# A change to a kernel

A Trainium2 kernel in Tile. Each change is traced through the code before it is run; then its result is given, and at the end why.

## The inputs

From the reference program:

~~~python
kernel_name = 'mk_adj_resnorm_d2_adj_256_068f74'
~~~

The reference program's inputs, by name, type and shape:

~~~text
x: float32 [2708, 256]
adj: float32 [2708, 2708]
L0_gnn_W1: float32 [64, 256]
L0_gnn_W2: float32 [64, 64]
L0_gnn_W3: float32 [64, 256]
L0_gnn_U1: float32 [2, 256, 256]
L0_gnn_U2: float32 [2, 256, 256]
L0_gnn_ln_g: float32 [256]
L0_gnn_ln_b: float32 [256]
L1_gnn_W: float32 [4, 256, 64]
L1_gnn_a: float32 [4, 128, 1]
~~~

## The kernel

This version passes the check below. Parts that the changes do not touch are left out, as marked.

~~~python
from contextlib import ExitStack
import concourse.bass as bass
import concourse.tile as tile
from concourse import mybir
from concourse.masks import make_identity
from concourse._compat import with_exitstack
F32 = mybir.dt.float32
BF16 = mybir.dt.bfloat16
I32 = mybir.dt.int32
AF = mybir.ActivationFunctionType
ALU = mybir.AluOpType
AX = mybir.AxisListType
PSUM = bass.MemoryType.PSUM
P = 128
# ... lines 15 to 17 left out
CHUNK = 512
CHUNKS_0, SORTED_0 = 16, 56
CHUNKS_1, SORTED_1 = 28, 48
SEGS = 7
GUESS = (-15.51493, 1.904322, -0.01908268)
# ... lines 23 to 31 stand in the diff
    ctx: ExitStack,
    tc: tile.TileContext,
    x: bass.AP,
    adj: bass.AP,
    adjT: bass.AP,
    w1T: bass.AP,
    w2T: bass.AP,
    w3T: bass.AP,
    u1T: bass.AP,
    u2T: bass.AP,
    ln_g: bass.AP,
    ln_b: bass.AP,
    gat_w: bass.AP,
    gat_a: bass.AP,
    out: bass.AP,
):
    nc = tc.nc
    N, D = x.shape
    DA = w1T.shape[1]
    STEPS = u1T.shape[0]
    H, _, FO = gat_w.shape
    DC = D // P
    NT = (N + P - 1) // P
    rows = [P] * 16 + [110] * 6
    assert sum(rows) == N and len(rows) == NT
# ... lines 57 to 62 stand in the diff
            groups[-1].append(t)
        else:
            groups.append([t])
    assert STEPS == 2 and DC == 2 and DA == 64 and H * FO == D
    const = ctx.enter_context(tc.tile_pool(name="const", bufs=1))
    small = ctx.enter_context(tc.tile_pool(name="small", bufs=4))
    def by_tile(dst, src, nt0=0, nt1=NT):
        t = nt0
        while t < nt1:
            u = t
            while u < nt1 and rows[u] == rows[t]:
                u += 1
            nc.sync.dma_start(
                dst[: rows[t], t - nt0 : u - nt0, :],
                src[off[t] : off[u]].rearrange("(t p) d -> p t d", p=rows[t]),
# ... lines 78 to 87 left out
    kept = ctx.enter_context(tc.tile_pool(name="kept", bufs=1, space=bass.MemoryType.DRAM))
# ... lines 89 to 97 left out
        for t0 in range(0, NT, step):
# ... lines 99 to 115 left out
        nc.scalar.activation(dst, src, AF.Copy, accum_out=sq)
        nc.gpsimd.tensor_scalar(nm, sq, -1.0 / D, None, op0=ALU.mult)
        yield
        nc.scalar.activation(dst, src, AF.Square, bias=nm, accum_out=sq)
# ... lines 120 to 123 left out
        nc.scalar.activation(dst, src, AF.Identity, scale=rs, bias=nb)
    def sources(t, pool, room, queue=nc.sync):
# ... lines 126 to 129 left out
        xT = pool.tile([P, DC, P], F32, name="xT")
# ... lines 131 to 158 left out
    GT = 8
    spans = [list(range(g, min(g + GT, NT))) for g in range(0, NT, GT)]
    GW = GT * rows[0]
# ... lines 162 to 166 left out
    line = const.tile([GT * H, P], F32, name="line")
    def share(g, tr):
# ... lines 169 to 174 left out
        nc.scalar.activation(line[:k, :m], tr[:k, 0, :m], AF.Exp, scale=1.0 - NEG_SLOPE)
# ... lines 176 to 183 left out
                    lines[2 * k + h].partition_broadcast(P),
                )
    first = list(range(GT, NT - LATE)) + list(range(GT)) + list(range(NT - LATE, NT))
# ... lines 187 to 193 stand in the diff
        nc.scalar.activation(bar, bar, AF.Square)
        if j in spans[g]:
            own = bar[:, off[j] - i0 : off[j + 1] - i0]
            nc.vector.tensor_tensor(own, own, ident[:k, :k], op=ALU.max)
# ... lines 198 to 204 stand in the diff
        grp = groups[n]
        tr = ps.tile([P, 4, P], F32, name="tr")
        for q, t in enumerate(grp):
            nc.tensor.transpose(
                tr[: rows[t], q, :m], e[:m, off[t] : off[t + 1]], ident[:m, :m]
            )
        eT = pool.tile([P, 4, P], F32, name="eT")
        k = rows[grp[0]]
        copy(eT[:k, : len(grp), :m], tr[:k, : len(grp), :m])
        return eT
    def weigh(acc, ahead, m, value, turn_next, between=None):
        for n, grp in enumerate(groups):
            eT, ahead = ahead, turn_next(n + 1)
            for q, t in enumerate(grp):
                nc.tensor.matmul(
                    acc, eT[: rows[t], q, :m], value(t),
                    start=(t == 0), stop=(t == NT - 1),
                )
            if between:
                between(n)
        return ahead
# ... lines 226 to 231 stand in the diff
            w2_sb = w0.tile([P, DA], F32, name="w2_sb")
            u_sb = w0.tile([P, STEPS, 2, DC, D], F32, name="u_sb")
            load_x(xe)
            nc.scalar.dma_start(w1_sb, w1T.rearrange("(c p) e -> p c e", p=P))
            nc.scalar.dma_start(w3_sb, w3T.rearrange("(c p) e -> p c e", p=P))
            for s in range(STEPS):
                nc.scalar.dma_start(w2_sb[s * DA : (s + 1) * DA, :], w2T)
            for s in range(STEPS):
                for k, u in enumerate((u1T, u2T)):
                    nc.scalar.dma_start(u_sb[:, s, k], u[s].rearrange("(c p) e -> p c e", p=P))
            NB = 24
            halves = w0.tile([P, NB], F32, name="halves")
            for k in range(NB):
                nc.gpsimd.memset(halves[:, k : k + 1], 2.0 ** (-k))
            keep = l0.enter_context(tc.tile_pool(name="keep", bufs=1))
            ep = l0.enter_context(tc.tile_pool(name="ep", bufs=2))
            wk = l0.enter_context(tc.tile_pool(name="wk", bufs=1))
            tpp = l0.enter_context(tc.tile_pool(name="tpp", bufs=4))
            adjp = l0.enter_context(tc.tile_pool(name="adjp", bufs=2))
            ps_lg = l0.enter_context(tc.tile_pool(name="ps_lg", bufs=2, space=PSUM))
            ps_tr = l0.enter_context(tc.tile_pool(name="ps_tr", bufs=2, space=PSUM))
            ps_ac = l0.enter_context(tc.tile_pool(name="ps_ac", bufs=2, space=PSUM))
# ... lines 254 to 259 left out
            def project(s, t, src):
                m = rows[t]
                lo, hi = s * DA, (s + 1) * DA
# ... lines 263 to 265 left out
                xT = rowp.tile([P, DC, P], F32, name="xT")
                nc.scalar.copy(xT[:, :, :m], tp[:, :, :m])
                pj = ps_sm.tile([P, 3, P], F32, name="sm")
                for n, w in enumerate((w1_sb, w3_sb)):
                    for c in range(DC):
                        nc.tensor.matmul(
                            pj[lo:hi, n, :m], w[:, c, :], xT[:, c, :m],
                            start=(c == 0), stop=(c == DC - 1),
                        )
                h1 = rowp.tile([P, P], F32, name="h1")
                nc.scalar.copy(h1[lo:hi, :m], pj[lo:hi, 0, :m])
                nc.scalar.copy(kT[lo:hi, off[t] : off[t + 1]], pj[lo:hi, 1, :m])
                nc.tensor.matmul(
                    pj[lo:hi, 2, :m], w2_sb[lo:hi, :], h1[lo:hi, :m], start=True, stop=True
                )
                nc.scalar.copy(qT[lo:hi, off[t] : off[t + 1]], pj[lo:hi, 2, :m])
            def scores(s, t):
                m = rows[t]
                lo, hi = s * DA, (s + 1) * DA
                e = ep.tile([P, N], F32, name="e")
                for c0, w in chunks:
                    lg = ps_lg.tile([P, CHUNK], F32, name="lg")
                    nc.tensor.matmul(
                        lg[:m, :w], qT[lo:hi, off[t] : off[t + 1]], kT[lo:hi, c0 : c0 + w],
# ... lines 290 to 307 stand in the diff
                    nc.vector.scalar_tensor_tensor(
                        scr[:m], e[:m], cand[:m], e[:m],
                        op0=ALU.is_ge, op1=ALU.mult, accum_out=mass[:m],
                    )
                jumps = [8, 4, 2, 1]
                for k, j in enumerate(jumps):
                    evaluate()
                    nxt = jumps[k + 1] if k + 1 < len(jumps) else 0
                    up, down = 2.0 ** nxt, 2.0 ** (nxt - j)
                    nc.vector.tensor_scalar(
                        hit[:m], mass[:m], tau[:m], up - down, op0=ALU.is_ge, op1=ALU.mult
                    )
# ... lines 320 to 326 stand in the diff
                    evaluate()
                    low = min(k + 1, NB - 1)
                    nc.vector.scalar_tensor_tensor(
                        hit[:m], mass[:m], tau[:m], bits[:m, k : k + 1],
                        op0=ALU.is_ge, op1=ALU.mult,
                    )
                    nc.vector.scalar_tensor_tensor(
                        cand[:m], hit[:m], bits[:m, low : low + 1], cand[:m],
                        op0=ALU.subtract, op1=ALU.add,
                    )
                theta = cand
                nc.vector.scalar_tensor_tensor(
                    e[:m], e[:m], theta[:m], e[:m],
# ... lines 340 to 359 stand in the diff
                count = wk.tile([P, N], F32, name="scr")
                nc.vector.tensor_tensor_scan(
                    count[:m], same[:m], same[:m], 0.0, op0=ALU.add, op1=ALU.max
                )
                nc.vector.scalar_tensor_tensor(
                    same[:m], count[:m], need[:m], same[:m], op0=ALU.is_ge, op1=ALU.mult
                )
                nc.vector.scalar_tensor_tensor(
# ... lines 368 to 374 stand in the diff
                m = rows[t]
                ac = ps_ac.tile([P, CHUNK], F32, name="ac")
                def turn_next(n):
                    return turned(e, m, n, tpp, ps_tr, nc.scalar.copy) if n < len(groups) else None
                weigh(ac[:m, :D], turn_next(0), m, lambda j: cur[: rows[j], j, 0:D], turn_next)
                nc.scalar.activation(dst, ac[:m, :D], AF.Copy, scale=rden[:m])
            def walk(s, t, dst):
                m = rows[t]
                blk = adjp.tile([P, NT, P], F32, name="blk")
                by_tile(blk[:, :, :m], adjT[:, off[t] : off[t + 1]])
                cur, w = (xe, D + 1) if s == 0 else (xf1, D)
                ac = ps_ac.tile([P, CHUNK], F32, name="ac")
                for j in range(NT):
                    nc.tensor.matmul(
                        ac[:m, :w], blk[: rows[j], j, :m], cur[: rows[j], j, 0:w],
                        start=(j == 0), stop=(j == NT - 1),
# ... lines 391 to 397 stand in the diff
                nc.vector.tensor_add(own[:m], ac[:m, :D], cur[:m, t, 0:D])
                nc.vector.tensor_scalar(dst, own[:m], r, None, op0=ALU.mult)
            def finish(t, xf2, xa2):
                m = rows[t]
                terms = (xf1[:m, t, :], xa1[:m, t, :], xf2[:m], xa2[:m])
                yT = rowp.tile([P, STEPS * 2 * DC, P], F32, name="yT")
                for n in range(STEPS):
# ... lines 405 to 411 left out
                    nc.scalar.copy(yT[:, 2 * DC * n : 2 * DC * (n + 1), :m], tp[:, :, :m])
                zp = ps_ac.tile([P, CHUNK], F32, name="ac")
                us = u_sb.rearrange("p s k c e -> p (s k c) e")
                for n in range(STEPS * 2 * DC):
# ... lines 416 to 429 left out
            for s in range(STEPS):
                cur = xe if s == 0 else xa1
                ahead = scores(s, 0)
                for t in range(NT):
                    m = rows[t]
                    e, tau = ahead
                    if t + 1 < NT:
                        ahead = scores(s, t + 1)
                    if s == 0:
                        xf, xa = xf1[:, t, :], xa1[:, t, :]
                    else:
                        xf = rowp.tile([P, D], F32, name="xf2")
                        xa = rowp.tile([P, D], F32, name="xa2")
                    walk(s, t, xf[:m])
                    rden = top_p(t, e, tau)
                    attend(t, e, rden, cur, xa[:m])
                    if s == 0:
                        project(1, t, xa)
                    else:
                        finish(t, xf, xa)
            for t in range(NT):
                for _ in sources(t, rowp, lambda: ps_tr.tile([P, 4, P], F32, name="tr")):
# ... lines 452 to 461 stand in the diff
        ps_lg, ps_wk, ps_at, ps_tr = (
            l0.enter_context(tc.tile_pool(name=name, bufs=bufs, space=PSUM))
            for name, bufs in (("ps_lg", 2), ("ps_wk", 1), ("ps_at", 1), ("ps_tr", 2))
        )
        HN = N // 2
        pieces = [(c, min(CHUNK, HN - c)) for c in range(0, HN, CHUNK)]
# ... lines 468 to 474 stand in the diff
        w2_sb = tmp[:DA, P : P + DA]
        w1_sb = heldp.tile([P, D], F32, name="xa1")[:DA].rearrange("p (c d) -> p c d", c=DC)
# ... lines 477 to 479 left out
            nc.scalar.dma_start(wkqk[:, :, 2 * h, :], w3T.rearrange("(c p) e -> p c e", p=P))
        xm = keep.tile([P, NT, D], F32, name="xm")
# ... lines 482 to 488 stand in the diff
            c = pool.tile([P, width], F32, name=name)
            nc.gpsimd.memset(c, value)
# ... lines 491 to 493 left out
        minus1 = constant("minus1", -1.0)
        power = constant("power", -STEP[4])
        ones = constant("ones", 1.0, 1, const)
        place = w0.tile([P, 8], F32, name="place")
        for k in range(8):
            nc.gpsimd.memset(place[:, k : k + 1], float(k))
        facts = [
            [
                constant(f"fact{s}{k}", v, NT, const)
                for k, v in enumerate((1.0, 1.0, 0.0, float(sorted_[s]), 0.0))
            ]
            for s in range(STEPS)
# ... lines 506 to 510 left out
        ba = keepb.tile([P, NT, D], F32, name="ba")
        qT = keep.tile([P, N], F32, name="qT")
        dram = l0.enter_context(tc.tile_pool(name="dram", bufs=1, space=bass.MemoryType.DRAM))
# ... lines 514 to 519 stand in the diff
            tr = ps_tr.tile([P, 4, P], F32, name="tr")
            for c in range(DC):
                nc.tensor.transpose(tr[:DA, c, :], w1_raw[:, c, :], ident)
            nc.vector.tensor_copy(w1_sb, tr[:DA, 0:DC, :])
            for c in range(DC):
                tr = ps_tr.tile([P, 4, P], F32, name="tr")
# ... lines 526 to 529 left out
        def project(s, c0, w, pj, xT, copy_q, copy_k):
            for lo, hi, h in ((c0, min(c0 + w, HN), 0), (max(c0, HN), c0 + w, 1)):
                if lo >= hi:
                    continue
                here, there = slice(h * DA, (h + 1) * DA), slice((1 - h) * DA, (2 - h) * DA)
                at = slice(lo - c0, hi - c0)
                for c in range(DC):
                    nc.tensor.matmul(
                        pj[:, at], wkqk[:, c, h : h + 2].rearrange("p h e -> p (h e)"),
                        xT[:, c, at], start=(c == 0), stop=(c == DC - 1),
                    )
                copy_k(kT[s][here, lo - h * HN : hi - h * HN], pj[here, at])
                copy_q(qT[there, lo:hi], pj[there, at])
                nc.gpsimd.dma_start(qT[here, lo:hi], qT[there, lo:hi])
        def turn(src, m, tp, copy, xT=None):
            if xT is None:
                xT = rowp.tile([P, DC, P], F32, name="xT")
            for c in range(DC):
                nc.tensor.transpose(
                    tp[:, c, :m], src[:m, c * P : (c + 1) * P], ident[:m, :m]
                )
            copy(xT[:, :, :m], tp[:, 0:DC, :m])
            return xT
# ... lines 553 to 560 stand in the diff
                for h in range(2):
                    part = slice(h * DA, (h + 1) * DA)
                    nc.tensor.matmul(
# ... lines 564 to 566 left out
                nc.scalar.activation(
                    halves[:m, :, c0 : c0 + w], lg[:m, :, :w], AF.Exp,
                    accum_out=zp[:m, n : n + 1],
# ... lines 570 to 575 left out
            tau = new("tau", m)
            nc.gpsimd.tensor_scalar(tau, z, TOP_P, None, op0=ALU.mult)
            return e, z, tau
        def new(name, m):
            return small.tile([P, 1], F32, name=name)[:m]
        def tally(t, e, rth, func, name):
            m = rows[t]
# ... lines 583 to 589 stand in the diff
            m = rows[t]
            y, slope, rth = (new(k, m) for k in ("y", "slope", "rth"))
            nc.gpsimd.tensor_copy(y, z.bitcast(I32))
# ... lines 593 to 599 left out
            nc.scalar.activation(rth, slope, AF.Exp, scale=y, bias=nguess0[:m])
            sign = tally(t, e, rth, AF.Sign, "sign")
            pos, kept, g, rth1 = (new(k, m) for k in ("pos", "kept", "g", "rth1"))
            nc.gpsimd.tensor_scalar(pos, sign, 0.5, N / 2 + 0.5, op0=ALU.mult, op1=ALU.add)
            nc.gpsimd.tensor_tensor(pos, pos, minus1[:m], op=ALU.pow)
            nc.gpsimd.tensor_mul(kept, tau, rth)
            yield
            over = tally(t, e, rth, AF.Relu, "over")
# ... lines 608 to 620 left out
        def bound(t, e, z, tau, rth, sign, over):
            m = rows[t]
            inv, kept, g, hi, huge = (new(k, m) for k in ("inv", "kept", "g", "hi", "huge"))
            nc.vector.tensor_scalar(
                inv, sign, 0.5, N / 2 + 0.5, op0=ALU.mult, op1=ALU.add
            )
            nc.vector.reciprocal(inv, inv)
            nc.vector.scalar_tensor_tensor(
                kept, tau, rth, over, op0=ALU.mult, op1=ALU.subtract
# ... lines 630 to 632 left out
            nc.vector.tensor_scalar(g, g, JUMP[2], None, op0=ALU.max)
            nc.vector.reciprocal(hi, rth)
            nc.vector.scalar_tensor_tensor(hi, hi, g, g, op0=ALU.mult, op1=ALU.mult)
# ... lines 636 to 648 stand in the diff
            cand = sortp.tile([P, CHUNKS_1, 8], F32, name="cand")[:m, : parts[s]]
            for n in range(parts[s]):
                if n == parts[s] // 2:
                    yield
                nc.vector.max(cand[:, n, :], src[:m, n * size : min(N, (n + 1) * size)])
            return cand
        def settle(s, t, e, cand, tau):
            m = rows[t]
            want = sorted_[s]
            _, nxt, most, above, left = (f[:m, t : t + 1] for f in facts[s])
            nc.vector.tensor_reduce(most, cand[:, :, 7], axis=AX.X, op=ALU.max)
            flat = cand.rearrange("p n k -> p (n k)")
            work = sortp.tile([P, CHUNKS_1 * 8], F32, name="work")[:m, : parts[s] * 8]
            top = sortp.tile([P, SORTED_0], F32, name="top")[:m, :want]
# ... lines 663 to 666 left out
            sums = sortp.tile([P, SORTED_0], F32, name="sums")[:m, :want]
            nc.vector.tensor_tensor_scan(sums, top, top, 0.0, op0=ALU.add, op1=ALU.max)
            nc.vector.scalar_tensor_tensor(
                sums, sums, tau, top, op0=ALU.subtract, op1=ALU.is_ge, accum_out=left
            )
            nc.vector.tensor_tensor_reduce(
                sums, sums, top, 1.0, 0.0, op0=ALU.mult, op1=ALU.max, accum_out=nxt
            )
            nc.vector.tensor_scalar(
# ... lines 676 to 681 stand in the diff
                upto = small.tile([P, SEGS], F32, name="upto")[:m]
                nc.vector.tensor_add(need, above, left)
                nc.vector.tensor_scalar(
                    need, need, -1.0, float(want), op0=ALU.mult, op1=ALU.add
                )
                nc.vector.tensor_scalar(work, flat, nxt, None, op0=ALU.is_equal)
# ... lines 688 to 695 left out
                nc.vector.tensor_scalar(wants[:m, t], upto, need, None, op0=ALU.add)
                few = sortp.tile([P, SEGS, 8], F32, name="few")[:m]
                none = sortp.tile([P, SEGS, 8], F32, name="none")[:m]
                nc.vector.tensor_tensor(
                    few, place[:m].unsqueeze(1).to_broadcast([m, SEGS, 8]),
                    wants[:m, t].unsqueeze(2).to_broadcast([m, SEGS, 8]), op=ALU.is_lt,
                )
                nc.vector.tensor_scalar(none, few, -1.0, None, op0=ALU.add)
                nc.vector.scalar_tensor_tensor(
# ... lines 705 to 720 stand in the diff
            if s:
                seen = yield from survey(t, e, z, tau)
                src, rest = bound(t, e, z, tau, *seen)
            else:
                src, rest = e, tau
# ... lines 726 to 741 stand in the diff
            blocks = [load(*queue[0]), load(*queue[1])]
            yield
            for n, (s, t, j0, j1) in enumerate(queue):
                m = rows[t]
                cur, w = (xe, D + 1) if s == 0 else (xm, D)
                while s and unfinished:
                    yield True
                blk = blocks.pop(0)
                if n + 2 < len(queue):
                    blocks.append(load(*queue[n + 2]))
                if j0 == 0:
                    ac = ps_wk.tile([P, CHUNK], F32, name="walk")
# ... lines 754 to 756 left out
                    else:
                        ca = finp.tile([P, D], F32, name="ca", bufs=4)
                    if s:
                        cb = finp.tile([P, D], F32, name="cb")
                        nc.sync.dma_start(ca[:m], x[off[t] : off[t + 1], :])
# ... lines 762 to 777 left out
        def after_walk0(t, ac, ca):
# ... lines 779 to 781 left out
            xf = rowp.tile([P, D + 1], F32, name="xf")
# ... lines 783 to 786 left out
            nc.gpsimd.tensor_add(xm[:m, t, :], xf[:m, :D], ca[:m])
            unfinished.remove(t)
        pair = []
        def after_attention0(t, xa):
            m = rows[t]
            yield
            if t % 2 == 0:
                pair[:] = [rowp.tile([P, DC, 2 * P], F32, name="xT2", bufs=1)]
            both = pair[0]
            xT = both[:, :, m * (t % 2) : m * (t % 2 + 1)]
            tp = ps_tr.tile([P, 4, P], F32, name="tr")
            turn(xa, m, tp, nc.scalar.copy, xT)
            yield
            if t % 2:
                pj = ps_tr.tile([P, 4, P], F32, name="tr").rearrange("p a b -> p (a b)")
                project(1, off[t - 1], 2 * m, pj, both, nc.scalar.copy, nc.scalar.copy)
                yield
            terms2(t, xT)
        def terms1(t, xT):
            m = rows[t]
# ... lines 807 to 813 stand in the diff
            nc.scalar.copy(cs[:m], cy[:m, 0:D])
            nc.scalar.copy(xe[:m, t, 0:D], cy[:m, D : 2 * D])
            nc.gpsimd.dma_start(c1[t][:m], cs[:m])
        def terms2(t, xT):
            m = rows[t]
# ... lines 819 to 825 stand in the diff
            nc.scalar.copy(cs[:m], cy[:m, 0:D])
            nc.scalar.copy(ba[:m, t, :], cy[:m, D : 2 * D])
            nc.gpsimd.dma_start(c2[t][:m], cs[:m])
# ... lines 829 to 835 stand in the diff
            while t not in held:
                yield
            nc.gpsimd.tensor_add(xt, ca[:m], cb[:m])
            nc.gpsimd.tensor_add(xt, xt, xw)
            nc.gpsimd.tensor_add(xt, xt, held.pop(t)[:m])
            nc.gpsimd.tensor_add(ca[:m], ca[:m], b_sb[:m])
            if t < NT - LATE:
                yield
# ... lines 844 to 849 stand in the diff
        owed = [0]
        def advance(parts):
            for g in list(parts):
                if next(g, parts) is parts:
                    parts.remove(g)
        def slot(spend, begin=None):
            advance(going)
# ... lines 857 to 862 stand in the diff
                owed[0] -= 1
# ... lines 864 to 873 stand in the diff
                if s and t == NT - 2:
                    share(0, ps_tr.tile([P, 4, P], F32, name="tr"))
# ... lines 876 to 884 stand in the diff
                            nc.gpsimd.dma_start(c3[t][:m], xa[:m])
                            stored.add(t)
                        elif s:
                            held[t] = xa
                        else:
# ... lines 890 to 908 stand in the diff
            for c in range(DC):
                nc.sync.dma_start(
                    wg[:, c], gat_w[:, c * P : (c + 1) * P, :].rearrange("h p o -> p h o")
                )
            nc.sync.dma_start(
# ... lines 914 to 919 stand in the diff
                    lo = FO * (1 - k)
                    nc.vector.tensor_mul(pr, wg[:, c], ga[:, :, lo : lo + FO])
                    nc.vector.tensor_reduce(
                        wx[:, c, D + k * H : D + (k + 1) * H], pr, axis=AX.X, op=ALU.add
                    )
        x_turned = ba.rearrange("p t d -> p (t d)")[:, : DC * N].rearrange(
            "p (c n) -> p c n", c=DC
        )
        def turn_x(grp):
            k = rows[grp[0]]
            w, c0 = k * len(grp), off[grp[0]]
            tp = ps_lg.tile([P, 2, CHUNK], F32, name="lg")
            for c in range(DC):
                for q, t in enumerate(grp):
# ... lines 934 to 937 left out
            for c, copy in enumerate((nc.scalar.copy, nc.vector.tensor_copy)):
                copy(x_turned[:, c, c0 : c0 + w], tp[:, c, :w])
            return c0, w
        with tc.manual_schedule(engines=engines):
            query_weights()
            ahead = turn_x(groups[0])
            for n in range(len(groups)):
                c0, w = ahead
                if n + 1 < len(groups):
                    ahead = turn_x(groups[n + 1])
                pj = ps_tr.tile([P, 4, P], F32, name="tr").rearrange("p a b -> p (a b)")
                project(
                    0, c0, w, pj, x_turned[:, :, c0 : c0 + w],
                    nc.scalar.copy, nc.vector.tensor_copy,
                )
            ahead = []
            for n in range(10):
# ... lines 955 to 968 stand in the diff
            while doing:
                slot(NT)
        def verdict(room):
            good = small.tile([P, 2, NT], F32, name="good")
            for s, r in enumerate(sorted_):
                z, nxt, most, above, left = facts[s]
                ok, more = good[:, s, :], small.tile([P, NT], F32, name="more")
                nc.vector.tensor_tensor(ok, most, nxt, op=ALU.is_le)
                nc.vector.scalar_tensor_tensor(
                    ok, nxt, 0.0, ok, op0=ALU.is_gt, op1=ALU.mult
# ... lines 979 to 1023 left out
    def layer1(ep, adjp, r=None, verdict=None, early=()):
        l1 = ExitStack()
        pp, rp, pj, keep = (
            l1.enter_context(tc.tile_pool(name=name, bufs=bufs))
# ... lines 1028 to 1031 left out
        ps_v = l1.enter_context(tc.tile_pool(name="ps_v", bufs=1, space=PSUM))
# ... lines 1033 to 1037 left out
        def settle(g, t, val, den, u, last):
            m = rows[t]
            cols = slice(off[t] - off[spans[g][0]], off[t + 1] - off[spans[g][0]])
            for q in range(2):
                nc.tensor.transpose(u[:m, q, :], val[:, q, cols], ident)
            nc.tensor.transpose(u[:m, 2, :], den[:, cols], ident)
            rden = small.tile([P, H], F32, name="rden")
            nc.vector.reciprocal(
                rden[:m], u[:m, 2, :].rearrange("p (h o) -> p h o", h=H)[:, :, 0]
            )
            res = pp.tile([P, H, FO], F32, name="res", bufs=5)
            sums = u[:m, 0:2, :].rearrange("p q (h o) -> p (q h) o", h=2)
            if last and t % 2:
                nc.vector.tensor_tensor(
                    res[:m], sums, rden[:m].unsqueeze(2).to_broadcast([m, H, FO]), op=ALU.mult
                )
            else:
                for h in range(H):
                    nc.scalar.activation(
                        res[:m, h, :], sums[:, h, :], AF.Copy, scale=rden[:m, h : h + 1]
                    )
            yield
            flat = res[:m].rearrange("p h o -> p (h o)")
            nc.gpsimd.tensor_add(flat, flat, xe[:m, t, 0:D])
            yield
            o = pp.tile([P, D], F32, name="o")[:m]
            if last:
                st = small.tile([P, 6], F32, name="ln_st")[:m]
                mv = small.tile([P, 2], F32, name="ln_mv")[:m]
                ve, rs, nb = (small.tile([P, 1], F32, name=f"ln_{k}")[:m] for k in ("ve", "rs", "nb"))
                nc.vector.bn_stats(st, flat)
                nc.vector.bn_aggr(mv, st)
                nc.vector.tensor_scalar(ve, mv[:, 1:2], LN_EPS, None, op0=ALU.add)
                nc.gpsimd.tensor_tensor(rs, ve, minus_half[:m], op=ALU.pow)
                nc.gpsimd.tensor_scalar(nb, mv[:, 0:1], rs, -1.0, op0=ALU.mult, op1=ALU.mult)
                yield
                nc.scalar.activation(o, flat, AF.Identity, scale=rs, bias=nb)
                nc.sync.dma_start(out[off[t] : off[t + 1], :], o)
                return
            yield from layernorm_beside(o, flat, m)
            yield
            nc.scalar.dma_start(out[off[t] : off[t + 1], :], o)
# ... lines 1080 to 1091 left out
        targets, masks, probs, acc = {0: r}, {}, {}, {}
# ... lines 1093 to 1100 left out
        def weights(n):
            if n < len(order):
# ... lines 1103 to 1105 left out
                bar = masks.pop(n)
                for h, pt in enumerate(probs[n]):
                    nc.vector.scalar_tensor_tensor(
                        pt[:k, :gw], targets[g][h // 2][:k, h % 2, :gw], tj[:k, j, h : h + 1],
                        bar, op0=ALU.max, op1=ALU.mult,
# ... lines 1111 to 1160 left out
        rest, running = [], []
# ... lines 1162 to 1184 left out
        for n in range(0, len(order), 2):
# ... lines 1186 to 1189 left out
            if i == 0:
                acc = [
# ... lines 1192 to 1194 left out
            last = i + 2 == NT
            if last:
                val = pp.tile([P, 2, GW], F32, name="val", bufs=1)
                den = pp.tile([P, GW], F32, name="den", bufs=1)
            for u in (n, n + 1):
                for k in range(2):
                    values(u, (2 * k, 2 * k + 1))
                    if last and u > n:
                        for c, (c0, w) in enumerate(cuts[g]):
                            copy = nc.scalar.copy if c == 0 else nc.vector.tensor_copy
# ... lines 1205 to 1209 left out
            if last:
                for c, (c0, w) in enumerate(cuts[g]):
                    copy = nc.scalar.copy if c == 0 else nc.vector.tensor_copy
                    copy(den[:, c0 : c0 + w], acc[2][c][:, :w])
                assert not rest
                rest = [(g, t, val, den) for t in spans[g]]
# ... lines 1216 to 1218 left out
        homes = [ps_v.tile([P, CHUNK], F32, name=f"acc{k}_{c}") for k in range(2) for c in range(2)]
# ... lines 1220 to 1227 left out
    with ExitStack() as both:
        adjp = both.enter_context(tc.tile_pool(name="adjp", bufs=3))
        ep = both.enter_context(tc.tile_pool(name="ep", bufs=3))
# ... lines 1231 to 1234 left out
    with tc.If(flag > 0):
        general_layer0()
        with ExitStack() as again:
            adjp = again.enter_context(tc.tile_pool(name="adjp", bufs=3))
            ep = again.enter_context(tc.tile_pool(name="ep", bufs=3))
# ... lines 1240 to 1255 left out
def kernel(**inputs):
# ... lines 1257 to 1263 left out
    for name, source, order in _ARGS:
# ... lines 1265 to 1267 left out
        args.append(
            nc.dram_tensor(
# ... lines 1270 to 1274 left out
    args.append(nc.dram_tensor("out_0_dram", shape, dt, kind="ExternalOutput").ap())
# ... lines 1276 to 1279 left out
~~~

## The check

Each version is built for the chip and then run in the instruction-level simulator with its race detector on. The run must end, and the outputs must be finite and agree with the reference within bounds. A version can fail by a data race, a semaphore race, a deadlock, NaN or inf, wrong values, a read of memory that it has not written, or a refusal by the build. The simulator fills memory that was never written with NaN and refuses most reads of bytes that still belong to an earlier tile. Tile gives a tile its slot at its first write; tiles of one tag take their slots in the order in which the code first writes them, while other ready work may be reordered; a deadlock over slots is found when the kernel is built.

## Change 1, to the kernel above

~~~diff
--- before.py
+++ after.py
@@ -23,9 +23,11 @@
 STEP = (0.8376, 6.606, 0.9177, 3.68, 3.28)
 JUMP = (0.665, 13.0, 0.2)
 NARROW = 26.0
+START = (4, 2)
 SPEND_BETWEEN, SPEND_1 = 7, (7, 6, 7, 7, 6, 7)
 HELD, WAITING = 6, 4
 LN2 = 0.6931471805599453
+SIDE, SQ, FIRST = 32, 4, 6
 Z_LOW, Z_HIGH = 1e-25, 1e30
 @with_exitstack
 def kernel_body(
@@ -57,6 +59,7 @@
     off = [sum(rows[:t]) for t in range(NT + 1)]
     chunks = [(c, min(CHUNK, N - c)) for c in range(0, N, CHUNK)]
     HT = NT // 2
+    WIDE, MASKED = NT * P, N + P - min(rows)
     groups = []
     for t in range(NT):
         if groups and len(groups[-1]) < 4 and rows[groups[-1][0]] == rows[t]:
@@ -187,7 +190,7 @@
     def neighbours(g, j, adjp):
         k = rows[j]
         i0, i1 = off[spans[g][0]], off[spans[g][-1] + 1]
-        bar = adjp.tile([P, NT - HT, P], F32, name="blk")
+        bar = adjp.tile([P, GT, P], F32, name="blk")
         bar = bar.rearrange("p t d -> p (t d)")[:k, : i1 - i0]
         nc.sync.dma_start(bar, adjT[off[j] : off[j + 1], i0:i1])
         nc.scalar.activation(bar, bar, AF.Sign)
@@ -198,7 +201,7 @@
         return bar
     def room(pool):
         return [
-            pool.tile([P, N], F32, name="e")[:, : 2 * GW].rearrange("p (h i) -> p h i", h=2)
+            pool.tile([P, WIDE], F32, name="e")[:, : 2 * GW].rearrange("p (h i) -> p h i", h=2)
             for _ in range(2)
         ]
     def turned(e, m, n, pool, ps, copy):
@@ -226,6 +229,7 @@
     def general_layer0():
         with ExitStack() as l0:
             rowp = l0.enter_context(tc.tile_pool(name="rowp", bufs=2))
+            few = l0.enter_context(tc.tile_pool(name="few", bufs=4))
             w0 = l0.enter_context(tc.tile_pool(name="w0", bufs=1))
             w1_sb = w0.tile([P, DC, DA], F32, name="w1_sb")
             w3_sb = w0.tile([P, DC, DA], F32, name="w3_sb")
@@ -290,18 +294,18 @@
                         start=True, stop=True,
                     )
                     nc.scalar.copy(e[:m, c0 : c0 + w], lg[:m, :w])
-                nmx = small.tile([P, 1], F32, name="nmx")
+                nmx = few.tile([P, 1], F32, name="nmx")
                 nc.vector.tensor_reduce(nmx[:m], e[:m], axis=AX.X, op=ALU.max, negate=True)
-                z = small.tile([P, 1], F32, name="z")
+                z = few.tile([P, 1], F32, name="z")
                 nc.scalar.activation(e[:m], e[:m], AF.Exp, bias=nmx[:m], accum_out=z[:m])
-                tau = small.tile([P, 1], F32, name="tau")
+                tau = few.tile([P, 1], F32, name="tau")
                 nc.vector.tensor_scalar(tau[:m], z[:m], TOP_P, None, op0=ALU.mult)
                 return e, tau
             def top_p(t, e, tau):
                 m = rows[t]
-                cand = small.tile([P, 1], F32, name="cand")
-                mass = small.tile([P, 1], F32, name="mass")
-                hit = small.tile([P, 1], F32, name="hit")
+                cand = few.tile([P, 1], F32, name="cand")
+                mass = few.tile([P, 1], F32, name="mass")
+                hit = few.tile([P, 1], F32, name="hit")
                 nc.vector.memset(cand, 2.0 ** (-15 + 8))
                 def evaluate():
                     scr = wk.tile([P, N], F32, name="scr")
@@ -320,7 +324,7 @@
                     nc.vector.scalar_tensor_tensor(
                         cand[:m], hit[:m], down, cand[:m], op0=ALU.add, op1=ALU.mult
                     )
-                bits = small.tile([P, NB], F32, name="bits")
+                bits = few.tile([P, NB], F32, name="bits")
                 nc.vector.tensor_scalar(bits[:m], halves[:m], cand[:m], None, op0=ALU.mult)
                 nc.vector.tensor_add(cand[:m], cand[:m], bits[:m, 1:2])
                 for k in range(1, NB):
@@ -340,20 +344,20 @@
                     op0=ALU.is_ge, op1=ALU.mult, accum_out=mass[:m],
                 )
                 same = wk.tile([P, N], BF16, name="same")
-                n_same = small.tile([P, 1], F32, name="n_same")
+                n_same = few.tile([P, 1], F32, name="n_same")
                 nc.vector.tensor_scalar(
                     same[:m], e[:m], theta[:m], None,
                     op0=ALU.is_equal, op1=ALU.add, accum_out=n_same[:m],
                 )
-                ntheta = small.tile([P, 1], F32, name="ntheta")
+                ntheta = few.tile([P, 1], F32, name="ntheta")
                 nc.vector.tensor_scalar(ntheta[:m], theta[:m], -1.0, None, op0=ALU.mult)
-                rth = small.tile([P, 1], F32, name="rth")
+                rth = few.tile([P, 1], F32, name="rth")
                 nc.vector.reciprocal(rth[:m], theta[:m])
-                above = small.tile([P, 1], F32, name="above")
+                above = few.tile([P, 1], F32, name="above")
                 nc.vector.scalar_tensor_tensor(
                     above[:m], n_same[:m], ntheta[:m], mass[:m], op0=ALU.mult, op1=ALU.add
                 )
-                need = small.tile([P, 1], F32, name="need")
+                need = few.tile([P, 1], F32, name="need")
                 nc.vector.tensor_sub(need[:m], tau[:m], above[:m])
                 nc.vector.tensor_mul(need[:m], need[:m], rth[:m])
                 nc.vector.tensor_scalar(need[:m], need[:m], 0.5, 1.0, op0=ALU.max, op1=ALU.add)
@@ -368,7 +372,7 @@
                     e[:m], same[:m], ntheta[:m], e[:m],
                     op0=ALU.mult, op1=ALU.add, accum_out=mass[:m],
                 )
-                rden = small.tile([P, 1], F32, name="rden")
+                rden = few.tile([P, 1], F32, name="rden")
                 nc.vector.reciprocal(rden[:m], mass[:m])
                 return rden
             def attend(t, e, rden, cur, dst):
@@ -391,7 +395,7 @@
                     )
                 r = rinv[:m, t : t + 1]
                 if s == 0:
-                    rsum = small.tile([P, 1], F32, name="rsum")
+                    rsum = few.tile([P, 1], F32, name="rsum")
                     nc.vector.tensor_scalar(rsum[:m], ac[:m, D : D + 1], 1.0, None, op0=ALU.add)
                     nc.vector.reciprocal(r, rsum[:m])
                 own = rowp.tile([P, D], F32, name="own")
@@ -452,10 +456,10 @@
                     pass
     def fast_layer0(ep, adjp):
         l0 = ExitStack()
-        heldp, finp, rowp, tpp, w0, keep, sortp, keepb, wk = (
+        heldp, finp, rowp, turns, w0, keep, sortp, keepb, wk = (
             l0.enter_context(tc.tile_pool(name=name, bufs=bufs))
             for name, bufs in (
-                ("heldp", HELD), ("finp", 2), ("rowp", 2), ("tpp", 3), ("w0", 1),
+                ("heldp", HELD), ("finp", 2), ("rowp", 2), ("turns", 3), ("w0", 1),
                 ("keep", 1), ("sortp", 1), ("keepb", 1), ("wk", 1),
             )
         )
@@ -468,7 +472,14 @@
         parts = (CHUNKS_0, CHUNKS_1)
         sorted_ = (SORTED_0, SORTED_1)
         seg = -(-N // CHUNKS_1) * (CHUNKS_1 // SEGS)
-        u_sb = w0.tile([P, 2, DC, STEPS, D], F32, name="u_sb")
+        def half():
+            return turns.tile([P, FIRST, SQ, SIDE, 2], F32, name="eT")
+        u_sb = [
+            half().rearrange("p g r b u -> p (g r b u)")[:, : DC * STEPS * D].rearrange(
+                "p (c s d) -> p c s d", c=DC, s=STEPS
+            ),
+            w0.tile([P, DC, STEPS, D], F32, name="u_sb"),
+        ]
         wkqk = w0.tile([P, DC, 3, DA], F32, name="wkqk")
         tmp = heldp.tile([P, D], F32, name="xa1")
         w1_raw = tmp[:, 0:P].rearrange("p (c e) -> p c e", c=DC)
@@ -482,7 +493,7 @@
         load_x(xm)
         for s in range(STEPS):
             for k, u in enumerate((u1T, u2T)):
-                nc.sync.dma_start(u_sb[:, k, :, s], u[s].rearrange("(c p) e -> p c e", p=P))
+                nc.sync.dma_start(u_sb[k][:, :, s], u[s].rearrange("(c p) e -> p c e", p=P))
         nc.sync.dma_start(g_sb, ln_g.partition_broadcast(P))
         nc.sync.dma_start(b_sb, ln_b.partition_broadcast(P))
         def constant(name, value, width=1, pool=w0):
@@ -514,6 +525,7 @@
         c1 = [dram.tile([P, D], F32, name=f"c1_{t}") for t in range(NT)]
         c2 = [dram.tile([P, D], F32, name=f"c2_{t}") for t in range(NT)]
         c3 = {t: dram.tile([P, D], F32, name=f"c3_{t}") for t in range(NT - WAITING)}
+        initial = []
         kT = [wk.tile([P, HN], F32, name="junk"), keep.tile([P, HN], F32, name="kT1")]
         rinv = keep.tile([P, NT], F32, name="rinv")
         def query_weights():
@@ -553,8 +565,8 @@
         def scores(s, t):
             m = rows[t]
             cols = slice(off[t], off[t + 1])
-            e = ep.tile([P, N], F32, name="e")
-            halves = e.rearrange("p (h n) -> p h n", h=2)
+            e = ep.tile([P, WIDE], F32, name="e")
+            halves = e[:, :N].rearrange("p (h n) -> p h n", h=2)
             zp = small.tile([P, 3], F32, name="zp")
             for n, (c0, w) in enumerate(pieces):
                 lg = ps_lg.tile([P, 2, CHUNK], F32, name="lg")
@@ -583,7 +595,7 @@
             acc = new(name, m)
             junk = wk.tile([P, HN], F32, name="junk").bitcast(BF16)
             nc.scalar.activation(
-                junk[:m], e[:m], func, scale=rth, bias=minus1[:m], accum_out=acc
+                junk[:m], e[:m, :N], func, scale=rth, bias=minus1[:m], accum_out=acc
             )
             return acc
         def survey(t, e, z, tau):
@@ -636,13 +648,21 @@
             nc.vector.tensor_scalar(huge, kept, NARROW, 1e38, op0=ALU.is_lt, op1=ALU.mult)
             nc.vector.tensor_add(hi, hi, huge)
             low, rest = new("low", m), new("rest", m)
-            scr = wk.tile([P, N], F32, name="scr")
+            scr = masked()
             nc.vector.scalar_tensor_tensor(
-                scr[:m], e[:m], hi, e[:m], op0=ALU.is_lt, op1=ALU.mult, accum_out=low
+                scr[:m, :N], e[:m, :N], hi, e[:m, :N], op0=ALU.is_lt, op1=ALU.mult, accum_out=low
             )
             nc.vector.tensor_sub(rest, low, z)
             nc.vector.tensor_add(rest, rest, tau)
             return scr, rest
+        def blocks_of(e):
+            return e.rearrange("p (q g b u) -> p q g b u", q=SQ, g=NT // 2, u=2)
+        def masked():
+            scr = wk.tile([P, MASKED], F32, name="scr")
+            if not initial:
+                initial.append(True)
+                nc.gpsimd.memset(scr[:, N:], 0.0)
+            return scr
         def candidates(s, t, src):
             m = rows[t]
             size = -(-N // parts[s])
@@ -676,6 +696,7 @@
                 sums, top, nxt, None, op0=ALU.is_gt, op1=ALU.add, accum_out=above
             )
             key = e
+            scr = None if s else masked()
             if s:
                 yield
                 need = new("need", m)
@@ -705,16 +726,29 @@
                     few, few, nxt, none, op0=ALU.mult, op1=ALU.add
                 )
                 yield
-                key = wk.tile([P, N], F32, name="scr")
+                key = scr = masked()
                 for k in range(SEGS):
                     cut = slice(k * seg, min(N, (k + 1) * seg))
                     nc.vector.match_replace(key[:m, cut], few[:, k, :], e[:m, cut], 3e38)
             yield
             den, rden = new("den", m), new("rden", m)
             nc.vector.scalar_tensor_tensor(
-                e[:m], key[:m], nxt, e[:m], op0=ALU.is_gt, op1=ALU.mult, accum_out=den
+                scr[:m, :N], key[:m, :N], nxt, e[:m, :N],
+                op0=ALU.is_gt, op1=ALU.mult, accum_out=den,
             )
             nc.vector.reciprocal(rden, den)
+            squares = blocks_of(e)
+            for t0, t1 in ((0, 16), (16, NT)):
+                for u in range(2):
+                    src = scr[:, off[t0 + u] : off[t0 + u] + P]
+                    src = bass.AP(
+                        src.tensor, src.offset,
+                        [src.ap[0], (2 * rows[t0], (t1 - t0) // 2), (1, P)],
+                    )
+                    nc.vector.transpose(
+                        squares[:, :, t0 // 2 : t1 // 2, :, u].rearrange("p q g b -> p g q b"),
+                        src.rearrange("p g (q a) -> p g q a", q=SQ),
+                    )
             return rden
         def search(s, t):
             e, z, tau = yield from scores(s, t)
@@ -726,16 +760,29 @@
             yield
             cand = yield from candidates(s, t, src)
             yield
-            ready[t] = e, (yield from settle(s, t, e, cand, rest))
+            ready[t] = yield from settle(s, t, e, cand, rest)
+            moves.extend((t, k, e) for k in range(2))
+        def move():
+            while moves and len(homes) < most[0]:
+                t, k, e = moves.pop(0)
+                homes[t, k] = home = half()
+                squares = blocks_of(e)
+                g0, g1 = ((0, FIRST), (FIRST, NT // 2))[k]
+                for r in range(SQ):
+                    for q in range(SQ):
+                        nc.sync.dma_start(
+                            home[q * SIDE : (q + 1) * SIDE, : g1 - g0, r],
+                            squares[r * SIDE : (r + 1) * SIDE, q, g0:g1],
+                        )
         def walks():
             queue = [
                 (s, t, j0, j1)
-                for s in range(STEPS) for t in range(NT) for j0, j1 in ((0, HT), (HT, NT))
+                for s in range(STEPS) for t in range(NT) for j0, j1 in ((0, 8), (8, 16), (16, NT))
             ]
             def load(s, t, j0, j1):
                 m = rows[t]
-                blk = adjp.tile([P, NT - HT, P], F32, name="blk")
-                if (s, t) < (0, 2):
+                blk = adjp.tile([P, GT, P], F32, name="blk")
+                if (s, t, j0) < (0, 1, 8):
                     nc.gpsimd.memset(blk[:, :, 0:1], 0.0)
                 by_tile(blk[:, :, :m], adjT[:, off[t] : off[t + 1]], j0, j1)
                 return blk
@@ -807,7 +854,7 @@
             cy = ps_tr.tile([P, 4, P], F32, name="tr").rearrange("p a b -> p (a b)")
             for c in range(DC):
                 nc.tensor.matmul(
-                    cy[:m], xT[:, c, :], u_sb[:, 0, c].rearrange("p s e -> p (s e)"),
+                    cy[:m], xT[:, c, :], u_sb[0][:, c].rearrange("p s e -> p (s e)"),
                     start=(c == 0), stop=(c == DC - 1),
                 )
             cs = rowp.tile([P, D], F32, name="cs")
@@ -819,7 +866,7 @@
             cy = ps_tr.tile([P, 4, P], F32, name="tr").rearrange("p a b -> p (a b)")
             for c in range(DC):
                 nc.tensor.matmul(
-                    cy[:m], xT[:, c, :m], u_sb[:, 1, c].rearrange("p s e -> p (s e)"),
+                    cy[:m], xT[:, c, :m], u_sb[1][:, c].rearrange("p s e -> p (s e)"),
                     start=(c == 0), stop=(c == DC - 1),
                 )
             cs = rowp.tile([P, D], F32, name="cs")
@@ -829,7 +876,7 @@
         def finish(t, ac, ca, cb):
             m = rows[t]
             xt = xe[:m, t, 0:D]
-            xw = rowp.tile([P, D], F32, name="xw")[:m]
+            xw = rowp.tile([P, D + 1], F32, name="xf")[:m, :D]
             nc.vector.tensor_add(xw, ac[:m, :D], xm[:m, t, :])
             yield
             nc.scalar.activation(xw, xw, AF.Copy, scale=rinv[:m, t : t + 1])
@@ -844,6 +891,7 @@
                 yield from norms(t, ca)
                 yield from sources(t, rowp, lambda: ps_tr.tile([P, 4, P], F32, name="tr"))
         going, doing, unfinished, stored = [], [], set(), set()
+        moves, homes, most = [], {}, [2]
         early = []
         ready, held = {}, {}
         stream = walks()
@@ -857,6 +905,7 @@
             if begin and begin[1] < NT:
                 going.append(search(*begin))
                 next(going[-1])
+            move()
             advance(doing)
             owed[0] += spend
             while owed[0] > 0:
@@ -864,10 +913,9 @@
                 if next(stream, True):
                     break
         def step(s, cur, spend):
-            turned_first = None
             for t in range(NT):
                 m = rows[t]
-                e, rden = ready[t]
+                rden = ready.pop(t)
                 ac = ps_at.tile([P, CHUNK], F32, name="att")
                 if s == 0 and t == NT - 1:
                     next(stream)
@@ -876,9 +924,17 @@
                 if s and t == NT - 1:
                     ahead.extend(room(ep))
                     spread(0, ahead)
-                def between(n):
-                    last = n == len(groups) - 1
-                    if last:
+                for n, grp in enumerate(groups):
+                    for j in grp:
+                        k, g = divmod(j // 2, FIRST)
+                        nc.tensor.matmul(
+                            ac[:, :D],
+                            homes[t, k][: rows[j], g, :, :, j % 2].rearrange("p r b -> p (r b)"),
+                            cur[: rows[j], j, 0:D], start=(j == 0), stop=(j == NT - 1),
+                        )
+                        if j in (2 * FIRST - 1, NT - 1):
+                            del homes[t, k]
+                    if n == len(groups) - 1:
                         xa = heldp.tile([P, D], F32, name="xa1")
                         nc.scalar.activation(xa[:m], ac[:m, :D], AF.Copy, scale=rden)
                         if s and t in c3:
@@ -890,19 +946,9 @@
                             doing.append(after_attention0(t, xa))
                     if s and (t, n) == (NT - 1, len(groups) - 2):
                         early.extend(neighbours(0, j, adjp) for j in first[:2])
-                    slot(spend[n], (s, t + 3) if n == len(groups) - 2 else None)
-                def turn_next(n):
-                    u = t + n // len(groups)
-                    if u == NT:
-                        return None
-                    return turned(ready[u][0], rows[u], n % len(groups), tpp, ps_tr, nc.scalar.copy)
-                turned_first = weigh(
-                    ac[:m, :D], turned_first or turn_next(0), m,
-                    lambda j: cur[: rows[j], j, 0:D], turn_next, between,
-                )
-                ready.pop(t)
+                    slot(spend[n], (s, t + 3) if n == START[s] else None)
         def layer1_weights():
-            tmp = wk.tile([P, N], F32, name="scr")
+            tmp = ep.tile([P, WIDE], F32, name="e")
             wg = tmp[:, 0 : DC * D].rearrange("p (c h o) -> p c h o", c=DC, h=H)
             ga = tmp[:, DC * D : DC * D + 2 * D].rearrange("p (h o) -> p h o", h=H)
             pr = tmp[:, DC * D + 2 * D : DC * D + 3 * D].rearrange("p (h o) -> p h o", h=H)
@@ -914,6 +960,7 @@
                 ga.rearrange("p h o -> p (h o)"),
                 gat_a.rearrange("h o u -> (h o u)").partition_broadcast(P),
             )
+            yield
             for c in range(DC):
                 nc.gpsimd.tensor_copy(wx[:, c, 0:D], wg[:, c].rearrange("p h o -> p (h o)"))
                 for k in range(2):
@@ -955,14 +1002,18 @@
                 slot(0, (0, n // 4) if n in (0, 4, 9) else None)
                 for t in range(n * NT // 10, (n + 1) * NT // 10):
                     terms1(t, x_turned[:, :, off[t] : off[t + 1]])
-            layer1_weights()
+                if n == 5:
+                    weights = layer1_weights()
+                    next(weights)
+            next(weights, None)
+            most[0] = 3
             step(0, xm, [0] * len(groups))
             while doing:
                 slot(SPEND_BETWEEN)
             for t in range(3):
                 for n in range(6):
                     slot(SPEND_BETWEEN, None if n else (1, t))
-                    if (t, n) == (2, 2):
+                    if (t, n) == (2, 3):
                         break
             step(1, ba, SPEND_1)
             owed[0] = 0
~~~

### Trace

1. The hunks in order.
- Constants `START = (4, 2)`, `SIDE, SQ, FIRST = 32, 4, 6`; `WIDE` = 22·128 = 2816; N = 16·128 + 6·110 = 2708, so `MASKED` = 2708 + 18 = 2726.
- Tag `blk` shrinks from [P, 11, P] to [P, 8, P]; tag `e` widens to 2816 columns.
- `general_layer0`: small tiles move to a new pool `few`, bufs 4.
- Pool `tpp` becomes `turns` (bufs 3, tag `eT`, 6·4·32·2·4 = 6144 bytes a slot); `u_sb[0]` takes one of its slots.
- `masked()` makes `scr` [P, 2726] in `wk` (bufs 1) and clears columns 2708 to 2725 on its first call only.
- `settle` writes the masked weights into `scr`, then four `nc.vector.transpose` calls go from `scr` into `e`.
- `move()` copies `e` into `homes` tiles, 16 DMAs each; `slot` calls it.
- `walks` loads three blocks a tile; the memset condition changes.
- `xw` moves to tag `xf`; `step` multiplies from `homes`; `layer1_weights` uses tag `e` and gains a `yield`; `most` goes from 2 to 3; the break moves to (2, 3).

2. Shapes. `bar` needs at most `GT`·128 = 1024 columns and `blk` holds 8·128 = 1024. The walk blocks span 8, 8 and 6 tiles, within 8. `room` takes 2·`GW` = 2048 of 2816 columns. `u_sb[0]` takes 2·2·256 = 1024 of 1536 columns. `layer1_weights` uses 512 + 768 = 1280 columns of `e`. All fit.

3. Space. `turns` grows from 3·2048 to 3·6144 bytes (+12288), `u_sb` in `w0` halves (−4096), `adjp` falls by 3·1536 (−4608), `ep` grows by 3·432 (+1296), `scr` by 72, tag `xw` goes (−2048), and the tags moved to `few` leave `small` where the fast path does not use them. The net is near +2.9 KB before that last item. Lines 78 to 97 and 506 to 510 are left out, so no total can be formed.

4. Which columns of `scr` do the transposes read? The pattern is `[src.ap[0], (2 * rows[t0], (t1 - t0) // 2), (1, P)]` from `off[t0 + u]`.
- t0 = 0, u = 0: start 0, step 256, 8 runs of 128, last column 1919. u = 1: start 128, last column 2047.
- t0 = 16, u = 0: start 2048, step 220, 3 runs, last start 2488, last column 2615.
- t0 = 16, u = 1: start 2158, runs at 2158, 2378, 2598; the last covers 2598 to 2725.
The access stays inside 2726 columns, and the later steps stay within a partition. The last run reads the 18 columns 2708 to 2725, which is the part `scr[:, N:]`.

5. Who writes those 18 columns, for each tile? The masking instruction writes `scr[:m, :N]`; `bound` writes `scr[:m, :N]`; `match_replace` cuts end at `min(N, (k + 1) * seg)`. The only writer past N is `nc.gpsimd.memset(scr[:, N:], 0.0)`, guarded by `if not initial`. Each call of `masked()` runs `wk.tile([P, MASKED], F32, name="scr")`, a new tile on the single slot.
- First call: `settle(0, 0)`, begun by `slot(0, (0, 0))` at n = 0. `initial` is empty, the memset runs, m = 128, and `scr[:128, :N]` is written. All four transposes read bytes of this tile.
- Second call: `settle(0, 1)`, begun at n = 4. `initial` is `[True]`, no memset. The tile gets the slot at its first write, `scr[:128, :2708]`. Transposes one to three read columns up to 2615, which it wrote. The fourth reads 2708 to 2725, last written under tile 0's `scr`.
The simulator refuses most reads of bytes that still belong to an earlier tile. This read happens on every schedule, at row tile 1 of step 0.

6. The same access has a second gap. `src = scr[:, ...]` spans all 128 partitions, while tiles 16 to 21 write only `scr[:110, :N]`. From `settle(0, 16)` partitions 110 to 127 hold an earlier tile's bytes. This comes fifteen tiles after step 5.

7. Is the transpose legal? Source and destination are fp32 in SBUF, each with three free dims (g, q, 32), 128 partitions. The Trainium skill, VectorE: DVE Perf Modes, states that this engine transposes independent 32×32 blocks into SBUF, which matches `SIDE`. The destination has innermost step 2 (index u); the Trainium skill does not say that such a step is barred or allowed, so a refusal stays a small open risk. Its VectorE neighbours, the masking write and `reciprocal`, touch `scr` and `e` as tracked tiles.

8. Layout. After the block transpose, `squares[r·32 + a, q, g, b, u]` holds the weight of row r·32 + b against column q·32 + a of tile 2g + u. `move` places it at `home[q·32 + a, g, r, b, u]`, so partition is the column index and (r b) the row index with step 2. `divmod(j // 2, 6)`: j = 0 gives (0, 0), j = 11 gives (0, 5), j = 12 gives (1, 0), j = 21 gives (1, 4); home 1 has g = 0 to 4 written. `[: rows[j]]` drops the overrun columns. The arithmetic is consistent, and `ac[:, :D]` is one group in one bank, begun at j = 0.

9. Can the `eT` slots deadlock? `u_sb[0]` holds one of three until the last `terms1`; `most = [2]` limits homes to (0,0) and (0,1) meanwhile. `most[0] = 3` follows the loop, so (1,0) takes the freed slot. Groups are 0–3, 4–7, 8–11, 12–15, 16–19, 20–21. Home (t,0) is deleted at n = 2, and that slot's `move` fetches (t+1,1); home (t,1) is deleted at n = 5, making room for (t+2,0). Each new home follows the matmuls that release its slot.

10. Can the `e` slots deadlock? Before `step`: e0 (n = 0), e1 (n = 4), the weights `tmp` (n = 5), e2 (n = 9). The fourth tile needs one release; e0 is released once both its homes are copied, which `most = 2` permits. In step 0, e(t+3) begins at n = 4 and wants the slot of e(t), whose last copy was issued at tile t−1, n = 2. In step 1 it begins at n = 2 with the same release behind it. The yields inside `scores` and `survey` are partly left out, so the timing of `ready.pop(t)` and `homes[t, k]` cannot be counted exactly; a missing key there would stop the build.

11. Removed parts. `turn_next` and its `ps_tr` tiles go, with their PE-to-ScalarE waits; the new chain is VectorE, DMA, PE through tracked tiles. `xw` shares the two `xf` slots with `after_walk0`, which belongs to step 0, while `finish` belongs to step 1. The matmul lines of `walks` (762 to 777) are left out.

12. Weighing. The build risks of steps 3, 7 and 10 would come first but none is shown by a printed line. The read of step 5 is certain: the fourth transpose of `settle(0, 1)` reads columns 2708 to 2725 of a fresh `scr` tile that only the first tile cleared. It precedes the partition gap of step 6, which is of the same kind. The forecast is a refused read of bytes held by an earlier tile.

Verdict before the run: it reads memory that it has not written, or goes out of bounds (chance of passing: 7 in 100).

### Result

The version read memory that it had not written, or went out of bounds.

~~~text
RuntimeError: Attempt to read data for sbuf tensor scr_679 (id: 84) accessed memory that's potentially conflicting with
  - scr_512 (line 661, id: 62)
~~~

## Trying a fix

Step 5 found this: `scr_679` is the new tile made by a later `masked()` call, and `scr_512` is the earlier owner of columns 2708 to 2725. One retained tile also closes the gap of step 6, because row tile 0 writes all 128 partitions.

~~~diff
--- before.py
+++ after.py
@@ -659,9 +659,9 @@
             return e.rearrange("p (q g b u) -> p q g b u", q=SQ, g=NT // 2, u=2)
         def masked():
-            scr = wk.tile([P, MASKED], F32, name="scr")
             if not initial:
-                initial.append(True)
+                scr = wk.tile([P, MASKED], F32, name="scr")
                 nc.gpsimd.memset(scr[:, N:], 0.0)
-            return scr
+                initial.append(scr)
+            return initial[0]
         def candidates(s, t, src):
             m = rows[t]
~~~

Every transpose now reads bytes of one tile, all written at row tile 0, and the space is unchanged. The new risk is two searches sharing `scr`: in step 1, `bound` and the last transposes lie six printed advances apart, searches start six slots apart, and older ones advance first. Left-out yields could break that, and a later fault in `move` or the homes may still be hidden, but the odds favour a pass. Chance of passing: 77 in 100.

The patched version passed the check.

The run confirms that one retained `scr` ends the refused read and that nothing hidden behind it fails in the simulator; it was not run on a chip. The patch cures the ownership fault and adds no order that the single slot did not already impose. The compute and the values that reach the output stay as they were, so by the code the patch mends only which tile owns the bytes, and what it quiets is the check. It gives up a fresh tile for each call, so overlapping searches would now overwrite silently. Clearing the padding and the unwritten partitions in each `masked()` call is another place to mend.

## Why change 1 failed

The deciding rule is the check's: most reads of bytes that still belong to an earlier tile are refused, this one among them, even where the single slot puts both tiles at one address. The kernel before the change also made a fresh `scr` each time, but N wide, with the printed reads in `candidates` and `settle` limited to `[:m]`.

By the code only the checker objects: the overrun lands in `home` partitions 110 to 127, which `[: rows[j]]` drops, and the rows of step 6 reach only `ac` partitions 110 to 127, which `ac[:m, :D]` leaves out. On a chip: not run.

The trace in hindsight. Step 5 decided it, on the columns counted in step 4. One sentence of step 7 is false: `nc.vector.reciprocal(rden, den)` touches neither `scr` nor `e`; of the two neighbours named there, only the masking write does. The forecast did not rest on it. In step 10, the sentence that e(t+3) wants the slot of e(t), last copied at tile t−1, does not hold at t = 0: by that step's own count e2 had already taken e0's slot, so e3 takes the slot of `tmp` or of e1. The forecast did not rest on that either.

The second gap, step 6, was not reached, and the patched version does not have it. The doubts of steps 3, 7 and 10 are settled for the build: space, the step-2 transpose destination and the keys of `ready` and `homes` were accepted, and no slot cycle was found (steps 9, 10). Step 8's layout agrees with the patched version's outputs in the simulator. Steps 3, 10 and 11 rested on left-out lines and said so.

To carry over. When a read is widened past what each trip writes, check that the padding is written under the same tile that is read: a fill guarded to run once covers only the first tile of a tag, and each later `tile()` call on that slot starts with nothing of its own.
